# Two graph attention layers over 3327 nodes, with gathered neighbour rows

A Trainium2 kernel in Tile, and a series of changes to it. Each change is traced through the code, then its result is given.

The first part projects each 128-row tile of `x` through `w0` on the TensorEngine, stores the rows and their head scores in `h0_d`, and turns the adjacency into lists of source indices in `idx`. `pace()` interleaves this with `listing` and with `sums_so_far`, which sums part of the neighbours of the first `EARLY` target tiles. `sparse` then walks `items`, a `Layer0` and a `Target` per tile: `gather` fetches neighbour rows by indirect DMA into the rings `srcs` and `ends`, VectorE forms the edge weights, and TensorE sums the rows in PSUM. `send` refills a ring slot only when the block that held it is in `sums_of`. The framework derives the semaphores from the recorded accesses of each tile, in the order in which the code issues them.

## The inputs

The reference program's inputs, by name, type and shape:

~~~text
x: float32 [3327, 1024]
adj: int32 [3327, 3327]
L0_gnn_W: float32 [1024, 1024]
L0_gnn_a_src: float32 [8, 128]
L0_gnn_a_dst: float32 [8, 128]
L1_gnn_W: float32 [1024, 1024]
L1_gnn_a1: float32 [1024, 1]
L1_gnn_a2: float32 [1024, 1]
~~~

## The kernel

This version passes the check below. Parts that the changes do not touch are left out, as marked.

~~~python
from collections import deque
from contextlib import ExitStack
import concourse.bass as bass
import concourse.tile as tile
from concourse import mybir
from concourse._compat import with_exitstack
from concourse.masks import make_identity
F32 = mybir.dt.float32
BF16 = mybir.dt.bfloat16
U8 = mybir.dt.uint8
I32 = mybir.dt.int32
AF = mybir.ActivationFunctionType
OP = mybir.AluOpType
AX = mybir.AxisListType
PSUM = bass.MemoryType.PSUM
DRAM = bass.MemoryType.DRAM
P = 128
SLOPE = 0.2
EPS = 1e-5
NONE = 1 << 20
@with_exitstack
def kernel_body(
# ... lines 23 to 33 left out
):
    nc = tc.nc
    N, D = x.shape
    H, DH = a0_src.shape
    NT = (N + P - 1) // P
    NP = NT * P
    NPAIR = NT // 2
    NTH = NT // 2
    KT = D // P
    HALF = 512
    CT = 4
    CW = CT * P
    GR = 32
    KMAX = 32
    GT = 32
    NG = P // GT
    EB = 4
    NB = NG * EB + 1
    WD = NP // 8
    HW0 = D + 2 * H
    HW = D + 4
    HP = 1088
    HG = HW0
    CUTS = (0, 342, 684, D + 1)
    CUTS0 = (0, 347, 694, HW0)
    HB = EB // 2
    HG2 = HB * P
    THR = NTH * P
    EARLY = NTH
    FIRST = 0, 1, EARLY, EARLY + 1
    XN, XR, XL = 1, 2, 2 + H
    XB = XL + KMAX
    NX, XE = XB + 1, XB + 1
    NY = XE + 2
    XS = 256
    chunks = [(c, min(CT, NT - c)) for c in range(0, NT, CT)]
    assert NT % 2 == 0 and D == 2 * HALF and DH == P and H * DH == D and w1.shape[1] == D
    def rows(t):
        return min(P, N - t * P)
    def pieces(t):
        n = rows(t)
        m = n // 16 * 16
        return [slice(0, m), slice(m, n)] if m < n else [slice(0, n)]
    def at(t, part):
        return slice(t * P + part.start, t * P + part.stop)
    const = ctx.enter_context(tc.tile_pool(name="const", bufs=1))
    scratch = ctx.enter_context(tc.tile_pool(name="scratch", bufs=1, space=DRAM))
    ident = const.tile([P, P], F32, name="ident")
    make_identity(nc, ident)
    x1_d = [scratch.tile([P, D], F32, name=f"x1_d{t}") for t in range(NT)]
    h0_d = scratch.tile([NP, HP], F32, name="h0_d")
    y_d = scratch.tile([NP, HP], F32, name="y_d")
    re_d = [scratch.tile([P, NB, H], F32, name=f"re_d{t}") for t in range(NT)]
    pen_d = [scratch.tile([P, NT, P], U8, name=f"pen_d{t}") for t in range(NT)]
    sd0 = const.tile([P, NT, 2, H], F32, name="sd0")
    cnt = const.tile([P, NT, 4], F32, name="cnt")
    loop = const.tile([P, NT], F32, name="loop")
    idx = const.tile([P, NT, NB], I32, name="idx")
    tgt = const.tile([P, NT, NB], F32, name="tgt")
    wt1 = const.tile([P, KT, D], F32, name="wt1")
    half_d = [scratch.tile([P, D], F32, name=f"half_d{t}") for t in range(EARLY)]
    dens = const.tile([P, EARLY, H], F32, name="dens")
    io_t = const.tile([P, P], F32, name="io_t")
    meets = const.tile([NG * H, P], F32, name="meets")
    heads = const.tile([NG * H, H], F32, name="heads")
    near = [const.tile([P, NG, HG], F32, name=f"near{b}") for b in range(HB)]
    class Rows:
        def __init__(self, pool, nh, sd=None):
            self.sd = sd or pool.tile([P, NT, 2, nh], F32, name=f"sd{nh}")
            self.s, self.d = self.sd[:, :, 0, :], self.sd[:, :, 1, :]
            self.a, self.b, self.nb = (pool.tile([P, NT, nh], F32, name=f"{n}{nh}") for n in ("a", "b", "nb"))
        def weights(self, t):
            nc.scalar.activation(self.a[:, t, :], self.d[:, t, :], AF.Exp)
            nc.scalar.activation(self.b[:, t, :], self.d[:, t, :], AF.Exp, scale=SLOPE)
            nc.vector.tensor_scalar(self.nb[:, t, :], self.b[:, t, :], -1.0, None, op0=OP.mult)
    def load_rows(dst, src, t):
        n = rows(t)
        if n < P:
            nc.gpsimd.memset(dst, 0.0)
        for r in pieces(t):
            nc.sync.dma_start(dst[r], src[at(t, r), :])
    def load_adj(dst, t):
        n = rows(t)
# ... lines 117 to 121 left out
        for r in pieces(t):
            nc.gpsimd.dma_start(dst[r, :N], adj[at(t, r), :])
    def spread(dst, a):
        nc.sync.dma_start(dst, bass.AP(tensor=a.tensor, offset=a.offset, ap=[[0, P], [1, D]]))
    class Phase:
        def __init__(self, ctx, name, banks):
            self.pool = ctx.enter_context(tc.tile_pool(name=name, bufs=1))
            self.banks = {}
            self.more_banks(ctx, name, banks)
        def more_banks(self, ctx, name, banks):
            psum = ctx.enter_context(tc.tile_pool(name=f"{name}_psum", bufs=1, space=PSUM))
            for tag, bufs in banks.items():
                self.banks[tag] = psum, bufs
        def bank(self, tag, shape, name, dt=F32):
            psum, bufs = self.banks[tag]
            return psum.tile(shape, dt, tag=tag, name=name, bufs=bufs)
        def sbuf(self, tag, shape, bufs, name=None, dt=F32):
            return self.pool.tile(shape, dt, tag=tag, name=name or tag, bufs=bufs)
        def turned(self, dst, src, g, scalar=True):
            tr = self.bank("T", [P, 4, P], "tr")
            for k in range(4):
                nc.tensor.transpose(tr[:, k, :], src[:, (4 * g + k) * P : (4 * g + k + 1) * P], ident)
            part = dst[:, 4 * g : 4 * g + 4, :]
            if scalar:
                nc.scalar.activation(part, tr, AF.Copy)
            else:
                nc.vector.tensor_copy(part, tr)
        def transposed(self, dst, src, halves=(1,)):
            for g in range(2):
                self.turned(dst, src, g, g in halves)
                yield
# ... lines 153 to 167 left out
        def layer_norm(self, ys):
            for _ in self.norm_steps(ys):
                pass
# ... lines 171 to 185 left out
        def iota(self, shape, pattern, name, mult=0, base=0, dst=None):
            raw = self.pool.tile(shape, I32, tag="iota", bufs=1, name="iota")
            nc.gpsimd.iota(raw, pattern=pattern, base=base, channel_multiplier=mult)
            dst = self.pool.tile(shape, F32, bufs=1, name=name) if dst is None else dst
            nc.vector.tensor_copy(dst, raw)
            return dst
        def edge_constants(self):
# ... lines 193 to 199 left out
            self.own_g = self.pool.tile([P, NG], F32, bufs=1, name="own_g")
# ... lines 201 to 203 left out
            part = self.pool.tile([P, 3, NB], I32, bufs=1, name="part")
# ... lines 205 to 217 left out
            nums = self.pool.tile([P, 1], I32, bufs=1, name="nums")
            nc.vector.tensor_scalar(nums, part[:, 0, NB - 1 :], GT - 1, None, op0=OP.bitwise_and)
            self.mvs = [self.pool.tile([P, 3, NY], BF16, bufs=1, name=f"mvs{n}") for n in range(4)]
# ... lines 221 to 227 left out
            self.io_k = self.pool.tile([P, NB], F32, bufs=1, name="io_k")
            nc.vector.tensor_copy(self.io_k, part[:, 0, :])
            self.io_l = self.iota([P, KMAX], [[1, KMAX]], "io_l")
            self.bit = self.pool.tile([P, 8, KMAX], I32, bufs=1, name="bit")
            self.base = self.pool.tile([P, 8, KMAX], F32, bufs=1, name="base")
            for b in range(8):
                first = (b & 1) * NP // 2 + (b >> 1 & 1) * NP // 4 + (b >> 2) * NP // 8 + 1
                nc.vector.memset(self.bit[:, b, :], 512 << b)
                nc.vector.memset(self.base[:, b, :], float(first))
        def largest(self, dst, src, half):
            for k in range(half * KMAX // 2, (half + 1) * KMAX // 2, 8):
                nc.vector.max(out=dst[:, k : k + 8], in_=src)
# ... lines 240 to 243 left out
    class Edges:
        def __init__(self, ph, t):
            self.ph, self.t = ph, t
            self.d, self.deg, self.end2 = cnt[:, t, :2], cnt[:, t, 2:3], cnt[:, t, 3:]
# ... lines 248 to 274 left out
        def ends(self, tri_b):
            op = self.ph.dd[:, self.t % 4 * 4 : self.t % 4 * 4 + 2]
            nc.tensor.matmul(op, tri_b, self.deg_b, start=True, stop=True)
            v = self.ph.sbuf("place_of", [P, 20], 4)
            end, off, low, high = (v[:, n : n + 2] for n in (0, 2, 4, 6))
            self.mid, self.over, self.offs = v[:, 8:10], v[:, 10:12], v[:, 12:14]
            self.more, self.mid2, self.start, self.off2 = (v[:, n : n + 1] for n in range(14, 18))
            nc.scalar.activation(end, op, AF.Copy)
            self.more_b = self.ph.sbuf("more_b", [P, 1], 4, dt=BF16)
            nc.gpsimd.tensor_tensor(off, end, self.d, OP.subtract)
            nc.gpsimd.tensor_tensor(self.mid, off, end, OP.add)
            nc.gpsimd.tensor_scalar(low, off, float(HG2), None, op0=OP.max)
            nc.gpsimd.tensor_scalar(high, end, float(HG2), None, op0=OP.max)
            nc.gpsimd.tensor_tensor(self.over, high, low, OP.subtract)
            nc.gpsimd.tensor_tensor(self.more, self.over[:, :1], self.over[:, 1:], OP.add)
            nc.gpsimd.tensor_copy(self.more_b, self.more)
            nc.gpsimd.tensor_tensor(self.deg, self.d[:, :1], self.d[:, 1:], OP.add)
            nc.gpsimd.tensor_copy(self.offs, off)
            nc.gpsimd.tensor_tensor(self.offs[:, :1], off[:, :1], self.d[:, 1:], OP.subtract)
            nc.gpsimd.tensor_tensor(self.offs[:, :1], self.offs[:, :1], self.over[:, :1], OP.subtract)
            mv = self.ph.mvs[self.t % 4][:, :, : XB + 1 : XB]
            nc.gpsimd.tensor_copy(mv[:, 0, :], self.offs)
            nc.gpsimd.tensor_tensor(mv[:, 1, :], self.offs, mv[:, 0, :], OP.subtract)
# ... lines 298 to 315 left out
        def columns(self, half):
# ... lines 317 to 327 left out
            ph.largest(self.pack, self.cols.rearrange("p a b -> p (a b)"), half)
        def ways(self):
            ph = self.ph
            away = self.away = ph.sbuf("away", [P, (EB + 1) * P], 1)
            for n in range(2):
                nc.scalar.activation(
                    away[:, n * HG2 : (n + 1) * HG2], ph.io_q, AF.Abs, bias=self.mid[:, n : n + 1], scale=-1.0
                )
            nc.scalar.activation(away[:, EB * P :], ph.io_e, AF.Abs, bias=self.mid2, scale=-1.0)
        def places(self):
# ... lines 338 to 345 left out
            nc.vector.tensor_scalar(self.place[:, EB * P :], away[:, EB * P :], self.more, None, op0=OP.is_lt)
        def spread(self):
            self.mvg = self.ph.sbuf("mvg", [P, NG, 3, NX], 2, dt=BF16)
            for g in range(NG):
                nc.scalar.activation(
                    self.mvg[:, g], self.mv[:, :, :NX], AF.Copy, scale=self.ph.own_g[:, g : g + 1]
                )
        def give(self, b):
            if b == 0:
                self.xp = self.ph.bank("S", [P, EB, XS], "xp")
            for n in range(3):
                if b == EB:
                    s = slice(XR, XL) if n == 2 else slice(XR, NY)
                    at = NG * NX - XR
                    nc.tensor.matmul(
                        self.xp[:, EB - 1, at + s.start : at + s.stop], self.place[:, b * P :], self.mv[:, n, s],
                        start=n == 0, stop=n == 2,
                    )
                    continue
                s = slice(XR, XL) if n == 2 else slice(b // HB, b // HB + XB)
                to = self.xp[:, b, : NG * NX].rearrange("p (g c) -> p g c", g=NG)
                nc.tensor.matmul(
                    to[:, :, s], self.place[:, b * P : (b + 1) * P], self.mvg[:, :, n, s], start=n == 0, stop=n == 2
                )
        def take(self):
            sbuf = self.ph.sbuf
            self.xs = sbuf("xs", [P, NB, KMAX + 3], 1)
            re = sbuf("re", [P, NB, H], 2)
            m = NB - 1
            xb = self.xp[:, :, : NG * NX].rearrange("p b (g c) -> p b g c", g=NG)
            xe = self.xp[:, EB - 1, NG * NX :]
            lists = self.xs[:, :m, :].rearrange("p (b g) c -> p b g c", g=NG)
            nc.scalar.activation(lists[:, :, :, 1 : KMAX + 1], xb[:, :, :, XL:XB], AF.Copy)
            nc.scalar.activation(lists[:, :HB, :, 0], xb[:, :HB, :, 0], AF.Copy)
            nc.scalar.activation(lists[:, HB:, :, 0], xb[:, HB:, :, XB], AF.Copy)
            nc.scalar.activation(self.xs[:, m, 1:], xe[:, H : H + KMAX + 2], AF.Copy)
            nc.scalar.activation(re[:, :m, :].rearrange("p (b g) h -> p b g h", g=NG), xb[:, :, :, XR:XL], AF.Copy)
            nc.scalar.activation(re[:, m, :], xe[:, :H], AF.Copy)
            nc.scalar.activation(tgt[:, self.t, :m].rearrange("p (b g) -> p b g", g=NG), xb[:, :, :, XN], AF.Copy)
            nc.scalar.activation(tgt[:, self.t, m:], xe[:, NY - 1 - XR : NY - XR], AF.Copy)
            nc.sync.dma_start(re_d[self.t], re)
# ... lines 387 to 404 left out
    with ExitStack() as own, tc.manual_schedule():
# ... lines 406 to 411 left out
        def load_x(t):
            if t < NT:
                xts[t] = ph.sbuf("x", [P, D], 3)
                load_rows(xts[t], x, t)
# ... lines 416 to 424 left out
        def project(t, c, paced=True, between=None):
            acc = accs[t, c] = bank("A", [P, CUTS0[c + 1] - CUTS0[c]], "mm")
            for k in range(KT):
                nc.tensor.matmul(
                    acc, xT[t][:, k, :], wt[:, k, CUTS0[c] : CUTS0[c + 1]], start=k == 0, stop=k == KT - 1
                )
                if k == 3 and between:
                    between()
                if paced and k % 2 == 1:
                    pace()
        def keep(t, c):
# ... lines 436 to 449 left out
        def count(t):
            if t < NT:
                lists[t].words(ads.pop(t), junk)
                load_mask(t + 3)
        def listing():
            for t in range(-1, NT):
                old, new = lists[t] if t >= 0 else None, lists[t + 1] if t + 1 < NT else None
                for s in range(4):
                    if old and s:
                        old.give(s - 1)
                    if new:
                        (new.keys, new.columns)[s // 2](s % 2)
                    if s == 1 and 2 < t + 3 < NT:
                        lists[t + 3].ends(tri_b)
                    if s == 3 and 2 < t + 3 < NT:
                        lists[t + 3].ends2(all_b)
                    yield
                if old:
                    old.give(EB - 1)
                    old.give(EB)
                    old.take()
                if new:
                    new.ways()
                count(t + 4)
                yield
                if old:
                    old.sources()
                    yield
                while new and t + 1 not in scored:
                    yield
                if new:
                    new.places()
                    yield
                    new.spread()
                    yield
        scored, kept, soon = set(), {}, []
        steps, slots, done = listing(), [0, 0], [0]
        def pace():
            slots[0] += 1
            while done[0] * slots[1] < slots[0] * (8 * (NT + 1)):
                done[0] += 1
                next(steps, None)
            if soon:
                next(soon[0], None)
        def sums_so_far():
            part = Phase(own, "part", {"L": 1})
            src = near
            bound = nc.gpsimd.to_reg(THR - 1)
            def fetch(s, b):
                for g in range(NG):
                    k = b * NG + g
                    nc.gpsimd.indirect_dma_start(
                        out=src[b][:, g, :], out_offset=None, in_=h0_d[:THR, :],
                        in_offset=bass.IndirectOffsetOnAxis(ap=idx[:, s, k : k + 1], axis=0),
                        bounds_check=bound, oob_is_err=False,
                    )
            def marks(s):
                oh = part.sbuf("oh", [P, HB * NG, GT], 2)
                nc.vector.tensor_tensor(
                    oh, io_t[:, :GT].unsqueeze(1).to_broadcast([P, HB * NG, GT]),
                    tgt[:, s, : HB * NG].unsqueeze(2).to_broadcast([P, HB * NG, GT]), OP.is_equal,
                )
                return oh
            def weights(b, re, oh):
                blk = slice(b * NG, (b + 1) * NG)
                w = part.sbuf("w", [P, NG, H], 4)
                nc.vector.tensor_tensor(w, src[b][:, :, D : D + H], re[:, blk, :], OP.mult)
                nc.vector.tensor_tensor(w, w, src[b][:, :, D + H :], OP.max)
                e = part.sbuf("e", [P, H * P], 2).rearrange("p (g h t) -> p g h t", g=NG, h=H)
                wide = [P, NG, H, GT]
                nc.vector.tensor_tensor(
                    e, oh[:, blk, :].unsqueeze(2).to_broadcast(wide), w.unsqueeze(3).to_broadcast(wide), OP.mult
                )
                return w, e
            def sums(acc, b, e, heads_):
                vals = src[b][:, :, :D].rearrange("p g (h d) -> p g h d", h=H)
                for h in heads_:
                    for g in range(NG):
                        nc.tensor.matmul(
                            acc[g * GT : (g + 1) * GT, h // 4, h % 4, :], e[:, g, h, :], vals[:, g, h, :],
                            start=b == 0 and h % 4 == 0, stop=b == HB - 1 and h % 4 == 3,
                        )
            def listed(s):
                re = part.sbuf("re", [P, HB * NG, H], 3)
                nc.sync.dma_start(re, re_d[s][:, : HB * NG, :])
                return re
            res = [listed(0), listed(1)]
            for _ in range(4):
                yield
            fetch(0, 0)
            yield
            yield
            fetch(0, 1)
            oh = marks(0)
            for _ in range(5):
                yield
            owed = None
            for s in range(EARLY):
                acc = part.bank("L", [P, 2, 4, DH], "part")
                made = []
                for b in range(HB):
                    if s:
                        fetch(s, b)
                    made.append(weights(b, res[0], oh))
                    yield
                    yield
                    if b == 0 and owed:
                        met = part.sbuf("met", [NG * H, P], 1)
                        nc.vector.tensor_tensor(met, den[: NG * H, :P], meets, OP.mult)
                    yield
# ... lines 560 to 567 left out
                den = ph.dd[:, P : 2 * P + H]
                for b in range(HB):
                    nc.tensor.matmul(
                        den[: NG * H, :P], made[b][0].rearrange("p g h -> p (g h)"),
                        oh[:, b * NG : (b + 1) * NG, :].rearrange("p g t -> p (g t)"),
                        start=b == 0, stop=b == HB - 1,
                    )
                z = part.sbuf("z", [P, 2, 4, DH], 1)
                for n in range(2):
                    nc.scalar.activation(z[:, n], acc[:, n], AF.Copy)
                nc.sync.dma_start(half_d[s], z.rearrange("p n h d -> p (n h d)"))
                if s + 2 < EARLY:
                    res.append(listed(s + 2))
                res.pop(0)
                yield
                if s + 1 < EARLY:
                    oh = marks(s + 1)
                yield
                def owed(s=s):
                    nc.tensor.matmul(den[:, P:], met, heads, start=True, stop=True)
                    nc.scalar.activation(dens[:, s, :], den[:, P:], AF.Copy)
            for b in range(HB):
                fetch(EARLY, b)
            met = part.sbuf("met", [NG * H, P], 1)
            nc.vector.tensor_tensor(met, den[: NG * H, :P], meets, OP.mult)
            owed()
        load_x(0)
        wt = pool.tile([P, KT, HW0], F32, bufs=1, name="wt")
        arow = [near[1][:1, 2 + n, :D] for n in range(2)]
        for n, a in enumerate((a0_src, a0_dst)):
            nc.sync.dma_start(arow[n], bass.AP(tensor=a.tensor, offset=a.offset, ap=[[D, 1], [1, D]]))
        av = near[1][:, 1, :D]
        spread(av, a0_dst)
        for k in range(KT):
            nc.sync.dma_start(wt[:, k, :D], w0[k * P : (k + 1) * P, :])
            if k == 4:
                load_x(1)
        load_x(2)
        one = pool.tile([1, P], F32, bufs=1, name="one")
        nc.vector.memset(one, 1.0)
        avs = first.bank("V", [P, NG, HALF], "avs")
        for n in range(4):
            half = slice(n % 2 * HALF, (n % 2 + 1) * HALF)
            nc.tensor.matmul(avs[:, n, :], one, arow[n // 2][:, half], start=True, stop=True)
        masks = [pool.tile([P, NP], U8, bufs=1, name=f"ad{n}") for n in range(5)]
        for ad in masks[:4]:
            nc.vector.memset(ad[:, N:], 0.0)
        nc.vector.memset(masks[4], 0.0)
        nc.vector.memset(masks[4][:, :1], 1.0)
        junk = pool.tile([P, THR], U8, bufs=1, name="junk")
        junk_h = pool.tile([P, DH], BF16, bufs=1, name="junk_h")
        def score_column(k):
            pr = [near[0][:, k % 2, :D], near[0][:, 2 + k % 2, :D] if k < 6 else near[1][:, 0, :D]]
            to = [wt[:, k, D + n * H : D + (n + 1) * H] for n in range(2)]
            heads = [pr[n].rearrange("p (h d) -> p h d", h=H) for n in range(2)]
            for n in range(2):
                if n and k < 6:
                    nc.gpsimd.tensor_tensor(pr[n], wt[:, k, :D], av, OP.mult)
                else:
                    a = avs[:, 2 * n : 2 * n + 2, :].rearrange("p a b -> p (a b)")
                    nc.vector.tensor_tensor(pr[n], wt[:, k, :D], a, OP.mult)
            nc.vector.tensor_reduce(to[0], heads[0], AX.X, OP.add)
            if k > 5:
                nc.vector.tensor_reduce(to[1], heads[1], AX.X, OP.add)
                return
            for h in range(H):
                nc.scalar.activation(junk_h, heads[1][:, h, :], AF.Copy, accum_out=to[1][:, h : h + 1])
        def turn(t):
            flip(t, 0, first)
            flip(t, 1)
        turn(0)
# ... lines 639 to 666 left out
        tri = pool.tile([P, P], F32, bufs=1, name="tri")
# ... lines 668 to 673 left out
        tri_b = pool.tile([P, P], BF16, bufs=1, name="tri_b")
# ... lines 675 to 680 left out
        all_b = pool.tile([P, P], BF16, bufs=1, name="all_b")
# ... lines 682 to 709 left out
        for t in range(3, NT):
# ... lines 711 to 713 left out
            if t == 12:
                n, own_a = NT - 1, pool.tile([P, NT], I32, bufs=1, name="own")
# ... lines 716 to 732 left out
            if t in (9, 10):
                table, w = (h0_d, HW0) if t == 9 else (y_d, HW)
                blank = pool.tile([P, 1, HP - w], F32, bufs=1, name=f"blank{t}")
# ... lines 736 to 760 left out
        flag = const.tile([1, 1], I32, name="flag")
# ... lines 762 to 767 left out
        def __init__(self, ph, t):
            self.ph, self.t = ph, t
        def prepare(self):
            self.r = self.ph.row(self.ph.r1, [self.t], 0)
            self.res = self.ph.sbuf("ys", [P, D], 4, "res")
            nc.sync.dma_start(self.res, x1_d[self.t])
        def begin(self):
            self.acc = [self.ph.bank(tag, [P, CUTS[1]], "acc1") for tag in "AAS"]
# ... lines 776 to 786 left out
    def layer1(targets, steps):
        targets[0].prepare()
        for t, tg in enumerate(targets):
            tg.begin()
            for j in range(steps):
                tg.step(j)
                if t and j == min(3, steps // 2):
                    targets[t - 1].finish()
                if t + 1 < NT:
                    if j == steps // 2:
                        targets[t + 1].prepare()
        targets[-1].finish()
    def sparse(own):
        ph = Phase(own, "sparse", {"A": 4, "S": 2, "T": 1, "E": 1})
        pool, bank, sbuf = ph.pool, ph.bank, ph.sbuf
        NS = 5
        srcs = near + [pool.tile([P, NG, HG], F32, bufs=1, name=f"src{n}") for n in range(HB, NS)]
        ends = [pool.tile([P, 1, HG], F32, bufs=1, name=f"end{n}") for n in range(2)]
        r1 = Rows(pool, 1)
        ys = [pool.tile([P, HW], F32, bufs=1, name=f"y{n}") for n in range(3)]
        for y in ys:
            nc.vector.memset(y[:, D:], 0.0)
            nc.vector.memset(y[:, D : D + 1], 1.0)
        way = bank("E", [P, HALF], "way")
        ident_b = pool.tile([P, P], BF16, name="ident_b")
        nc.vector.tensor_copy(ident_b, ident)
        none_b = pool.tile([P, 1], BF16, name="none_b")
        nc.vector.memset(none_b, 0.0)
        wc = pool.tile([P, 2, KT], F32, bufs=1, name="wc")
        wa = [pool.tile([P, D], F32, bufs=1, name=f"wa{n}") for n in range(2)]
        avs = [sbuf("z", [P, D], 3, "av") for _ in range(2)]
        def score_weights():
            for n in range(2):
                for k in range(KT):
                    pr = sbuf("pr", [P, D], 1)
                    nc.vector.scalar_tensor_tensor(
                        pr, wt1[:, k, :], 1.0, avs[n], op0=OP.mult, op1=OP.mult, accum_out=wc[:, n, k : k + 1]
                    )
                    if k % 3 == 2:
                        yield
                for g in range(2):
                    tr = bank("T", [P, 4, P], "tr")
                    for k in range(4):
                        nc.tensor.transpose(
                            tr[:, k, :], wc[:, n, 4 * g + k : 4 * g + k + 1].to_broadcast([P, P]), ident
                        )
                    nc.scalar.activation(wa[n][:, g * HALF : (g + 1) * HALF], tr.rearrange("p a b -> p (a b)"), AF.Copy)
                yield
        def run(work, steps=1):
            while work and steps:
                try:
                    next(work[0])
                    steps -= 1
                except StopIteration:
                    work.popleft()
        ahead = deque([score_weights()])
        listed = {}
        reach = {THR: nc.gpsimd.to_reg(THR - 1), NP: nc.gpsimd.to_reg(NP - 1)}
        stored = set()
        taken = [[(0, b) for b in range(HB)], []]
        def gather(table, w, t, b):
            end, n = b == EB, THR if b < HB else NP
            ring = ends if end else srcs
            s = ring[len(taken[end]) % len(ring)]
            taken[end].append(None)
            for g in range(NG if b < EB else 1):
                nc.gpsimd.indirect_dma_start(
                    out=s[:, g, :w], out_offset=None, in_=table[:n, :],
                    in_offset=bass.IndirectOffsetOnAxis(ap=idx[:, t, b * NG + g : b * NG + g + 1], axis=0),
                    bounds_check=reach[n], oob_is_err=False,
                )
            return s
        def get_edges(t):
            listed[t] = sbuf("re", [P, NB, H], 3)
            nc.sync.dma_start(listed[t], re_d[t])
# ... lines 862 to 871 left out
        class Layer0:
            def __init__(self, t, n):
                self.t, self.n, self.src, self.made = t, n, {}, {}
                self.blocks = tuple(range(HB if t < EARLY else 0, EB + 1))
            def ready(self, b):
                return True
            def prepare(self):
                self.re = listed.pop(self.t)
                self.oh, self.oh2 = marks(self.t)
                self.y = ys[self.n % 3]
                load_rows(self.y[:, :D], x, self.t)
                self.h = sbuf("own", [P, HW0], 2)
                nc.sync.dma_start(self.h, h0_d[self.t * P : (self.t + 1) * P, :HW0])
                if self.t < EARLY:
                    self.half = sbuf("xT", [P, KT, P], 2, "half").rearrange("p k q -> p (k q)")
                    nc.sync.dma_start(self.half, half_d[self.t])
            def own(self):
# ... lines 889 to 894 left out
                for n in range(H):
                    d = slice(n * DH, (n + 1) * DH)
                    if t < EARLY:
                        nc.vector.scalar_tensor_tensor(
# ... lines 899 to 904 left out
            def begin(self):
                self.acc = [bank("A", [P, 4, DH], "acc") for _ in range(2)]
            def fetch(self, b):
                self.src[b] = gather(h0_d, HW0, self.t, b)
            def weights(self, b):
                s = self.src[b]
                ng, wide = (NG, GT) if b < EB else (1, P)
                blk = slice(b * NG, b * NG + ng)
                oh = self.oh[:, blk, :] if b < EB else self.oh2.unsqueeze(1)
                wp = way[:, (b % 4) * NG * H : (b % 4 * NG + ng) * H].rearrange("p (g h) -> p g h", g=ng)
                nc.vector.tensor_tensor(wp, s[:, :, D : D + H], self.re[:, blk, :], OP.mult)
                nc.vector.tensor_tensor(wp, wp, s[:, :, D + H : D + 2 * H], OP.max)
                w = sbuf("w", [P, NG, H], 4)
                nc.scalar.activation(w, wp if b < EB else wp.to_broadcast([P, NG, H]), AF.Copy)
                e = sbuf("e", [P, H * P], 3).rearrange("p (g h t) -> p g h t", g=ng, h=H)
                nc.vector.tensor_tensor(
                    e, oh.unsqueeze(2).to_broadcast([P, ng, H, wide]),
                    wp.unsqueeze(3).to_broadcast([P, ng, H, wide]), OP.mult,
                )
                self.made[b] = w, e
# ... lines 925 to 962 left out
            def close(self):
                pass
# ... lines 965 to 992 left out
        class Target:
            blocks = tuple(range(EB + 1))
            def __init__(self, t, n):
                self.t, self.n, self.src, self.made = t, n, {}, {}
            def ready(self, b):
                return stored.issuperset(range(NTH if b < HB else NT))
            def prepare(self):
                t = self.t
                tr = way[:, 3 * P :]
                nc.tensor.transpose(tr, r1.s[:, t, :].to_broadcast([P, P]), ident)
                self.r = way[:, ((t + 1) % 2) * P : ((t + 1) % 2 + 1) * P].rearrange("p (g t) -> p g t", g=NG)
                nc.scalar.activation(
                    self.r.rearrange("p g t -> p (g t)"), tr, AF.Exp, scale=1 - SLOPE
                )
                self.oh, self.oh2 = marks(t)
                self.res = ys[self.n % 3]
                nc.sync.dma_start(self.res, y_d[t * P : (t + 1) * P, :HW])
            def own(self):
# ... lines 1011 to 1016 left out
                nc.vector.tensor_tensor(es[:, :1], es[:, 1:], loop[:, t : t + 1], OP.mult)
            def fetch(self, b):
                self.src[b] = gather(y_d, HW, self.t, b)
            def begin(self):
                self.acc = {c: bank("A", [P, CUTS[1]], "acc1") for c in (2, 0, 1)}
            def weights(self, b):
                s = self.src[b]
                ng = NG if b < EB else 1
                wide = [P, ng, P // ng]
                raw = way[:, 2 * P : 3 * P].rearrange("p (g t) -> p g t", g=ng)
                r = self.r if b < EB else self.r.rearrange("p g t -> p (g t)").unsqueeze(1)
                oh = self.oh[:, b * NG : (b + 1) * NG, :] if b < EB else self.oh2.unsqueeze(1)
                nc.vector.tensor_tensor(raw, r, s[:, :, D + 1 : D + 2].to_broadcast(wide), OP.mult)
                nc.vector.tensor_tensor(raw, raw, s[:, :, D + 2 : D + 3].to_broadcast(wide), OP.max)
                es = sbuf("es", [P, P], 3).rearrange("p (g t) -> p g t", g=ng)
                nc.vector.tensor_tensor(es, raw, oh, OP.mult)
                self.made[b] = es
# ... lines 1034 to 1058 left out
            def finish(self):
# ... lines 1060 to 1063 left out
                for g in range(2):
                    half = slice(g * HALF, (g + 1) * HALF)
                    acc = bank("S", [P, HALF], "mm")
                    for k in range(KT):
                        nc.tensor.matmul(acc, xT[:, k, :], wt1[:, k, half], start=k == 0, stop=k == KT - 1)
                        if k in (1, 3, 5):
                            yield
# ... lines 1071 to 1078 left out
        def pipeline(items, fetches):
            left, sums_of, sent = [], set(), [0]
            plans = {
                len(Target.blocks): ((), (1,), (1,), (1,), (1,), (1,)),
                len(Target.blocks) - HB: ((), (1, 1), (1, 1), (1,)),
                Target: ((2,), (2, 1), (2, 1), (1, 1), (1, 1), (1,)),
            }
            def rest(i, n):
                it = items[i] if i < len(items) else items[-1]
                plan = plans[Target] if isinstance(it, Target) else plans[len(it.blocks)]
                for who in plan[n]:
                    k = i - who
                    if 0 <= k < len(left):
                        next(left[k], None)
            def send():
                while sent[0] < len(fetches):
                    i, b = fetches[sent[0]]
                    end = b == EB
                    ring = len(ends) if end else NS
                    held = taken[end][-ring:]
                    if len(held) == ring and held[0] not in sums_of or not items[i].ready(b):
                        return
                    items[i].fetch(b)
                    taken[end][-1] = (i, b)
                    sent[0] += 1
            def get(i):
                if i < len(items) and isinstance(items[i], Layer0):
                    get_edges(items[i].t)
            get(0)
            items[0].prepare()
            for av, a in zip(avs, (a1_src, a1_dst)):
                spread(av, a)
            for b in range(HB):
                items[0].src[b] = near[b]
            send()
            items[0].weights(items[0].blocks[0])
            for i, it in enumerate(items):
                after = items[i + 1] if i + 1 < len(items) else None
                turn = isinstance(it, Target) and isinstance(items[i - 1], Layer0)
                it.begin()
                nb = len(it.blocks)
                for j, b in enumerate(it.blocks):
                    if j == 0 and i:
                        items[i - 1].close()
                        if turn:
                            for _ in left[i - 1]:
                                pass
                            send()
                            it.weights(b)
                        rest(i, 0)
                    if j == 0:
                        get(i + 1)
                    if j == nb // 2 and after:
                        after.prepare()
                    if j == 0:
                        it.own()
                    if j + 1 < nb:
                        it.weights(it.blocks[j + 1])
                    elif after and type(after) is type(it):
                        after.weights(after.blocks[0])
                    it.sums(b)
                    sums_of.add((i, b))
                    send()
                    rest(i, j + 1)
                    run(ahead, 2 if i == 0 else 1)
                left.append(it.finish())
            items[-1].close()
            for i in (len(items), len(items) + 1):
                for n in range(EB + 2):
                    rest(i, n)
                    run(ahead)
            run(ahead, -1)
        late, early = list(range(EARLY, NT)), list(range(EARLY))
        order = []
        for k in range(NTH - 2):
            order += [late[k], early[k]]
        order += early[NTH - 2 :] + late[NTH - 2 :]
        items = [Layer0(t, n) for n, t in enumerate(order)]
        items += [Target(t, NT + t) for t in range(NT)]
        fetches = [(i, b) for i, it in enumerate(items[:NT]) for b in it.blocks][HB:]
        for c in (range(HB), range(HB, EB + 1)):
            fetches += [(NT + i, b) for i in range(2) for b in c]
        fetches += [(NT + i, b) for i in range(2, NT) for b in Target.blocks]
        with tc.manual_schedule():
            pipeline(items, fetches)
    def by_pairs(own):
        ph = Phase(own, "dense", {"A": 4, "S": 2, "T": 2})
        pool, bank, sbuf = ph.pool, ph.bank, ph.sbuf
        r0, ph.r1 = Rows(pool, H, sd0), Rows(pool, 1)
        ones = pool.tile([P, GR], F32, name="ones")
        nc.vector.memset(ones, 1.0)
        part = pool.tile([P, 1], F32, name="part")
        nc.vector.memset(part, 1.0 / GR)
        ident_b = pool.tile([P, P], BF16, bufs=1, name="ident_b")
        nc.vector.tensor_copy(ident_b, ident)
# ... lines 1174 to 1177 left out
            nc.vector.tensor_scalar(ad, ad, 0.0, None, op0=OP.not_equal)
            pen = sbuf("pen1", [P, CT, NTH, P], 1, "pen", U8)[:, :2].rearrange("p a b c -> p (a b) c")
            for j0 in range(0, NT, 8):
                m = min(8, NT - j0)
                mt = bank("S", [P, 8, P], "mt", BF16)
                for j in range(m):
                    nc.tensor.transpose(mt[:, j, :], ad[:, (j0 + j) * P : (j0 + j + 1) * P], ident_b)
                nc.vector.tensor_copy(pen[:, j0 : j0 + m, :], mt[:, :m, :])
            nc.sync.dma_start(pen_d[t], pen)
        hs = [near[b][:, g, : D + 1] for b in range(HB) for g in range(NG)]
        hs += [pool.tile([P, D + 1], F32, bufs=1, name=f"h{t}") for t in range(len(hs), NT)]
        for t, h in enumerate(hs):
            nc.sync.dma_start(h[:, :D], h0_d[t * P : (t + 1) * P, :D])
        def project1(t):
            xt = sbuf("ys", [P, D], 4, "x1")
            nc.sync.dma_start(xt, x1_d[t])
            xT = sbuf("xT", [P, KT, P], 1)
            for _ in ph.transposed(xT, xt):
                pass
            acc = [bank("A", [P, HALF], "mm") for _ in range(2)]
            for k in range(KT):
                for g in range(2):
                    nc.tensor.matmul(
                        acc[g], xT[:, k, :], wt1[:, k, g * HALF : (g + 1) * HALF], start=k == 0, stop=k == KT - 1
                    )
            h = hs[t]
            nc.gpsimd.memset(h[:, D:], 1.0)
            for g in range(2):
                nc.scalar.activation(h[:, g * HALF : (g + 1) * HALF], acc[g], AF.Copy)
            ph.a1 = []
            for n, a in enumerate((a1_src, a1_dst)):
                ph.a1.append(sbuf("ys", [P, D], 4, "a1"))
                spread(ph.a1[n], a)
            ph.score1(h[:, :D], t)
        pens = {}
        def load_pen(c):
            t0, nt = chunks[c]
            for half in range(2):
                pens[half] = sbuf(f"pen{half}", [P, CT, NTH, P], 1, dt=U8)
                for i in range(nt):
                    nc.sync.dma_start(pens[half][:, i], pen_d[t0 + i][:, half * NTH : (half + 1) * NTH, :])
        for c, (t0, nt) in enumerate(chunks):
            load_pen(c)
            ys = [sbuf("ys", [P, D], 4) for _ in range(nt)]
            for i, y in enumerate(ys):
                load_rows(y, x, t0 + i)
            w = nt * P
            for hd in range(H):
                r = ph.row(r0, range(t0, t0 + nt), hd)
                acc, total = bank("A", [P, CW], "acc"), bank("S", [P, CW], "sum")
                for j in range(NT):
# ... lines 1229 to 1233 left out
                    nc.tensor.matmul(
                        acc[:, :w], hs[j][:, hd * DH : (hd + 1) * DH], e, start=j == 0, stop=j == NT - 1
                    )
                    nc.tensor.matmul(total[:GR, :w], ones, e, start=j == 0, stop=j == NT - 1)
# ... lines 1238 to 1257 left out
            def prepare(self):
                super().prepare()
                self.pen = sbuf(f"pen{self.t % 2}", [P, NT, P], 1, "pen1", U8)
                nc.sync.dma_start(self.pen, pen_d[self.t])
# ... lines 1262 to 1278 left out
_INS = ["x", "adj", "L0_gnn_W", "L0_gnn_a_src", "L0_gnn_a_dst", "L1_gnn_W", "L1_gnn_a1", "L1_gnn_a2"]
_OUT = ((3327, 1024), "float32")
def kernel(**inputs):
# ... lines 1282 to 1286 left out
    for name in _INS:
        a = _np.ascontiguousarray(inputs[name])
        arrays[f"in_{name}_dram"] = a
        args.append(nc.dram_tensor(f"in_{name}_dram", a.shape, mybir.dt.from_np(a.dtype), kind="ExternalInput").ap())
    shape, dtype = _OUT
    o = nc.dram_tensor("out_dram", shape, mybir.dt.from_np(_np.dtype(dtype)), kind="ExternalOutput").ap()
# ... lines 1293 to 1297 left out
~~~

## The check

Each version is built for the chip and then run in the instruction-level simulator with its race detector on. The run must end, and the outputs must be finite and agree with the reference within bounds. A version can fail by a data race (a PSUM bank conflict among them), a semaphore race, a deadlock, NaN or inf, wrong values, a read of memory that it has not written, or a refusal by the build. The simulator fills memory that was never written with NaN and refuses most reads of bytes that still belong to an earlier tile. Tile gives a tile its slot at its first write; tiles of one tag take their slots in the order in which the code first writes them, while other ready work may be reordered; a deadlock over slots is found when the kernel is built.

## Change 1, to the kernel above

~~~diff
--- before.py
+++ after.py
@@ -593,10 +593,10 @@
             owed()
         load_x(0)
         wt = pool.tile([P, KT, HW0], F32, bufs=1, name="wt")
-        arow = [near[1][:1, 2 + n, :D] for n in range(2)]
+        arow = [first.pool.tile([1, D], F32, bufs=1, name=f"arow{n}") for n in range(2)]
         for n, a in enumerate((a0_src, a0_dst)):
             nc.sync.dma_start(arow[n], bass.AP(tensor=a.tensor, offset=a.offset, ap=[[D, 1], [1, D]]))
-        av = near[1][:, 1, :D]
+        av = first.pool.tile([P, D], F32, bufs=1, name="av")
         spread(av, a0_dst)
         for k in range(KT):
             nc.sync.dma_start(wt[:, k, :D], w0[k * P : (k + 1) * P, :])
~~~

The rows `arow` and the spread vector `av` get tiles of their own in `first.pool` instead of slices of `near[1]`. Two things are to be checked: whether `first.pool` has room for these tiles while `near` stays in `const`, and whether every read of `av` in `score_column` and of `arow` in the `avs` matmuls comes before `first` gives up its bytes.

`arow` takes two tiles of 4,096 bytes per partition and `av` one, 12,288 in all; `const` and `pool` keep their sizes. Later `part` opens beside the same `const` and `pool` with `oh` 2,048, `w` 512, `e` 8,192, `re` 768, `met` 512 and `z` 4,096 bytes, 16,128 together. `first` is closed by then: its `avs` fills 4 PSUM banks, and with 2 for `L`, 2 for `S` and 2 for `A` that makes 10, against the 8 banks that the Trainium skill's PSUM page states. No printed line of the kernel above puts a tile in `first.pool`, so the space that later serves `part` takes the 12,288 bytes.

The four matmuls `nc.tensor.matmul(avs[:, n, :], one, arow[n // 2][:, half], ...)` follow the loads of `arow` in the same straight run of code and write a bank of `first`. `score_column` reads `av` for `k < 6`, and every call of it also reads `avs`, which belongs to `first` as well; `Phase` enters its pool and banks on one `ctx`. The release of a tile depends on all its accessors, so no later tile gets these bytes while a read is pending.

Verdict: it passes the check.

Result: the version passed the check.

## Change 2, on top of change 1

~~~diff
--- before.py
+++ after.py
@@ -586,8 +586,6 @@
                 def owed(s=s):
                     nc.tensor.matmul(den[:, P:], met, heads, start=True, stop=True)
                     nc.scalar.activation(dens[:, s, :], den[:, P:], AF.Copy)
-            for b in range(HB):
-                fetch(EARLY, b)
             met = part.sbuf("met", [NG * H, P], 1)
             nc.vector.tensor_tensor(met, den[: NG * H, :P], meets, OP.mult)
             owed()
~~~

The loop that calls `fetch(EARLY, b)` at the end of `sums_so_far` is removed, and `sparse` is left as it was. Two things are to be checked: whether the last `met` product and `owed()` still read `den` after the matmuls that fill it, and whether `near` holds the rows of item 0's first `HB` blocks when `pipeline` hands it over as `src`.

For each `s` the matmuls into `den[: NG * H, :P]` and the definition of `owed` stand inside the loop over `range(EARLY)`. After it come the product `met` from that region and `owed()`, which writes `den[:, P:]` and copies it to `dens`. The removed lines wrote only `src[b]`, which is `near`, so the recorded order from the matmuls to `met` to `owed()` is untouched, and this place holds.

The last `fetch(s, b)` that remains has `s = EARLY - 1`, so `near` ends with rows named by `idx[:, 12, :]`. In `sparse`, `order[0]` is `late[0]`, tile 13, whose `blocks` begin at 0. `pipeline` sets `items[0].src[b] = near[b]`, `taken` lists `(0, 0)` and `(0, 1)` as already placed, and `fetches` is cut by `[HB:]`, so the first gather is `(0, 2)` into `srcs[2]`. No printed line gathers tile 13's blocks 0 and 1 from `h0_d` any more.

`weights` then combines tile 12's neighbour rows with tile 13's `re` and `oh`. Everything read is written and finite, so nothing traps: nodes 1664 to 1791 aggregate the wrong neighbours, and layer 1 carries the error to the output.

Verdict: it gives wrong values.

Result: the version gave wrong values.

~~~text
output 0 (3327, 1024): relative error 7.065e-02 (under 2e-2 is asked for); farthest at (1768, 385): 1.3852989673614502 for -1.8988289833068848
~~~

## Change 3, to the kernel above

~~~diff
--- before.py
+++ after.py
@@ -603,7 +603,7 @@
             if k == 4:
                 load_x(1)
         load_x(2)
-        one = pool.tile([1, P], F32, bufs=1, name="one")
+        one = first.pool.tile([1, P], F32, bufs=1, name="one")
         nc.vector.memset(one, 1.0)
         avs = first.bank("V", [P, NG, HALF], "avs")
         for n in range(4):
~~~

The tile `one` is allocated from `first.pool` instead of `pool`. Two things are to be checked: whether every matmul that reads `one` comes before `first` is closed and its bytes go to a later tile, and whether `first.pool` has room for `one` beside the `near` tiles and the tiles of `pool`.

The memset `nc.vector.memset(one, 1.0)` writes the tile, and its printed readers are the four matmuls `nc.tensor.matmul(avs[:, n, :], one, ...)` a few lines on, in the same straight run of code. Those matmuls fill `avs`, which is `first.bank("V", ...)`, and every later `score_column` reads `avs`. `first` is still open after the last of the four, since `turn(0)` further on takes a bank from it through `flip(t, 0, first)`; `Phase` enters its SBUF pool and its banks on one `ctx`. The release of `one` depends on all its accessors, so a tile that later receives the bytes waits for those TensorE reads, and the memset is ordered before them by the same tracking.

`one` is `[1, P]` in F32, 512 bytes on each partition. `pool` is live while `first` is open, so the sum of the two pools beside `near` in `const` is unchanged: 512 bytes less in one and 512 more in the other. Once `first` is closed, 512 bytes more are free than in the kernel above, so no later pool, `part` included, has less room.

Verdict: it passes the check.

Result: the version passed the check.
